# A change to a kernel

A Trainium2 kernel in raw Bass. Each change is traced through the code before it is run; then its result is given, and at the end why.

## The inputs

From the reference program:

~~~python
kernel_name = 'mk_rec_standalone_d1_rec_r8_8636de'
_drawn_inputs = setup_inputs
def setup_inputs(seed: int=0):
    np.random.seed(seed)
    _w = jnp.asarray
    def _rec_inputs():
        import jax
        import jax.numpy as jnp
        _rk = jax.random.key(seed)
        r_bottom_output = -0.000185639 + 0.999941 * jax.random.normal(jax.random.fold_in(_rk, 1), (2048, 27, 128), jnp.float32)
        return r_bottom_output
    r_bottom_output = _rec_inputs()
    def _L0_rec_setup():
        import jax, jax.numpy as jnp
        import numpy as np
        BATCH, NUM_INPUTS, EMB = (4096, 27, 128)
        TOP_SIZES = [1024, 1024, 512, 256, 1]
        INPUT_DIMS = NUM_INPUTS * (NUM_INPUTS - 1) // 2 + EMB + 1
        _TRIL_R, _TRIL_C = np.tril_indices(NUM_INPUTS, k=-1)
        key = jax.random.key(seed)
        ks = jax.random.split(key, 12)
        inp = {'bottom_output': jax.random.normal(ks[0], (BATCH, NUM_INPUTS, EMB), jnp.float32)}
        dims = [INPUT_DIMS] + TOP_SIZES
        for i in range(5):
            fan_in, fan_out = (dims[i], dims[i + 1])
            W = jax.random.normal(ks[1 + 2 * i], (fan_out, fan_in), jnp.float32) * np.sqrt(2.0 / (fan_in + fan_out))
            b = jax.random.normal(ks[2 + 2 * i], (fan_out,), jnp.float32) * np.sqrt(1.0 / fan_out)
            if i == 0:
                W = W.at[:, -1].set(0.0)
            inp[f'W{i}'] = W
            inp[f'b{i}'] = b
        return inp
    _L0_rec_all = _L0_rec_setup()
    _L0_rec_in = {k: v for k, v in _L0_rec_all.items() if k in ('W0', 'b0', 'W1', 'b1', 'W2', 'b2', 'W3', 'b3', 'W4', 'b4')}
    del _L0_rec_all
    return {'r_bottom_output': r_bottom_output, 'L0_rec_W0': _L0_rec_in['W0'], 'L0_rec_b0': _L0_rec_in['b0'], 'L0_rec_W1': _L0_rec_in['W1'], 'L0_rec_b1': _L0_rec_in['b1'], 'L0_rec_W2': _L0_rec_in['W2'], 'L0_rec_b2': _L0_rec_in['b2'], 'L0_rec_W3': _L0_rec_in['W3'], 'L0_rec_b3': _L0_rec_in['b3'], 'L0_rec_W4': _L0_rec_in['W4'], 'L0_rec_b4': _L0_rec_in['b4']}
def setup_inputs(seed=0):
    import zlib
    import numpy as np
    out = dict(_drawn_inputs(seed))
    spreads = {}
    factors = {'L0_rec_b0': 8.0, 'L0_rec_b1': 8.0, 'L0_rec_b2': 4.431}
    for name, (base, spread) in spreads.items():
        noise = np.random.default_rng([zlib.crc32(name.encode()), seed]).standard_normal(out[name].shape)
        drawn = base * np.exp(spread * noise) if base else spread * noise
        out[name] = jnp.asarray(drawn.astype(out[name].dtype))
    for name, factor in factors.items():
        out[name] = (out[name] * factor).astype(out[name].dtype)
    return out
~~~

## The kernel

This version passes the check below.

~~~python
import numpy as np
import concourse.bass as bass
from concourse import mybir
from contextlib import ExitStack
BATCH, INPUTS, EMB = 2048, 27, 128
SIZES = [1024, 1024, 512, 256]
P = 128
CHUNK = 512
CHUNKS = BATCH // CHUNK
SUB = 128
SUBS = CHUNK // SUB
GROUP = 4
QUAD = P // GROUP
SLICE_GROUPS = 8
HALF_GROUPS = SLICE_GROUPS // 2
SCOLS = SLICE_GROUPS * GROUP * INPUTS
BANK = 512
SLICES_SUB = SUB // (GROUP * SLICE_GROUPS)
SLICES = SUBS * SLICES_SUB
HALVES = 2 * SLICES
APART = (INPUTS - 1) // 2
PAIR_TILES = 3
M_TILE = INPUTS // PAIR_TILES
PAIRS_TILE = M_TILE * APART
KT0 = 1 + PAIR_TILES
ZERO_ROW = PAIRS_TILE
XSLOTS = 4
KT1, KT2, KT3 = SIZES[0] // P, SIZES[1] // P, SIZES[2] // P
MT0, MT1, MT2, MT3 = (s // P for s in SIZES)
TILES = MT0 + MT1 + MT2 + MT3
STAGE = 1024
W0_LOADS = KT0
W2_LOADS = KT2 * SIZES[2] // STAGE
W3_LOADS = 2
LOADS = W0_LOADS + W2_LOADS + W3_LOADS
assert LOADS % 2 == 0 and MT1 % 2 == 0 and SLICES % XSLOTS == 0
def pair_features():
    rows = np.full((KT0, P), -1)
    rows[0] = np.arange(EMB)
    for t in range(PAIR_TILES):
        for i in range(PAIRS_TILE):
            m, k = M_TILE * t + i // APART, 1 + i % APART
            flat = (INPUTS + 1) * m + k
            if m == INPUTS - 1:
                r, c = k - 1, k + APART
            else:
                r, c = flat // INPUTS, flat % INPUTS
            hi, lo = max(r, c), min(r, c)
            rows[1 + t, i] = EMB + hi * (hi - 1) // 2 + lo
    rows[KT0 - 1, ZERO_ROW] = EMB + INPUTS * (INPUTS - 1) // 2
    return rows
def rec_program(nc, x_t, x0_t, w0, w1, w2, w3, w4, biases, b4, out):
    f32, f32r = mybir.dt.float32, mybir.dt.float32r
    ALU = mybir.AluOpType
    ACT = mybir.ActivationFunctionType
    ctx = ExitStack()
    with ctx:
        def sb(name, shape, dt=f32):
            return ctx.enter_context(nc.sbuf_tensor(name, shape, dt))
        def sem(name):
            return ctx.enter_context(nc.semaphore(name))
        w0h, w0l = sb("w0h", [P, KT0, SIZES[0]], f32r), sb("w0l", [P, KT0, SIZES[0]], f32r)
        w1h, w1l = sb("w1h", [P, 2, KT1 * P], f32r), sb("w1l", [P, 2, KT1 * P], f32r)
        w2h, w2l = sb("w2h", [P, KT2 * SIZES[2]], f32r), sb("w2l", [P, KT2 * SIZES[2]], f32r)
        w3h, w3l = sb("w3h", [P, KT3 * SIZES[3]], f32r), sb("w3l", [P, KT3 * SIZES[3]], f32r)
        w4raw = sb("w4raw", [P, MT3, 1])
        w4s = sb("w4s", [P, MT3, 2], f32r)
        stage = sb("stage", [P, 2, STAGE])
        bias = sb("bias", [P, MT0 + MT1 + MT2 + MT3])
        bias4 = sb("bias4", [P, 1])
        ident = sb("ident", [P, P])
        xraw = sb("xraw", [P, XSLOTS, SCOLS])
        xs = sb("xs", [P, XSLOTS, 2, SLICE_GROUPS * GROUP, QUAD], f32r)
        x0raw = sb("x0raw", [P, CHUNK])
        grams2 = sb("grams2", [P, 2, SLICE_GROUPS, 2, INPUTS])
        grams = sb("grams", [P, SUB // GROUP, INPUTS])
        turned = sb("turned", [P, INPUTS, QUAD])
        sums = sb("sums", [P, INPUTS * INPUTS + APART])
        pairs = sb("pairs", [P, PAIR_TILES * PAIRS_TILE])
        featH, featL = sb("featH", [P, KT0, CHUNK], f32r), sb("featL", [P, KT0, CHUNK], f32r)
        h1h, h1l = sb("h1h", [P, MT0, CHUNK], f32r), sb("h1l", [P, MT0, CHUNK], f32r)
        h2h, h2l = sb("h2h", [P, 2, CHUNK], f32r), sb("h2l", [P, 2, CHUNK], f32r)
        act_out = sb("act_out", [P, 2, CHUNK])
        ysum = sb("ysum", [P, SUBS])
        y = sb("y", [P, CHUNKS * SUBS])
        H3 = MT0 - MT2
        work = ctx.enter_context(nc.psum_tensor("work", [P, 2, BANK], f32))
        acc = ctx.enter_context(nc.psum_tensor("acc", [P, 4, BANK], f32))
        gps = ctx.enter_context(nc.psum_tensor("gps", [P, 2, BANK], f32))
        small_in = sem("small_in")
        w_in = [sem(f"w_in{i}") for i in range(2)]
        x_in = [sem(f"x_in{i}") for i in range(XSLOTS)]
        x0_in = sem("x0_in")
        ident_zero, ident_done, pads_done, zero_done = sem("ident_zero"), sem("ident_done"), sem("pads_done"), sem("zero_done")
        w0_hi, w0_done = sem("w0_hi"), sem("w0_done")
        w_hi, w_done = sem("w_hi"), sem("w_done")
        w4_hi, w4_done = sem("w4_hi"), sem("w4_done")
        xh_done, xl_done = sem("xh_done"), sem("xl_done")
        gram_done, grams_out, half_sums = sem("gram_done"), sem("grams_out"), sem("half_sums")
        turned_done, sums_done, pairs_done = sem("turned_done"), sem("sums_done"), sem("pairs_done")
        pairs_t, pairs_hi, pairs_lo = sem("pairs_t"), sem("pairs_hi"), sem("pairs_lo")
        dense_hi, dense_done = sem("dense_hi"), sem("dense_done")
        tile_done, relu_done, hi_done, split_done = sem("tile_done"), sem("relu_done"), sem("hi_done"), sem("split_done")
        logits_done, ysum_done, y_done, out_done = sem("logits_done"), sem("ysum_done"), sem("y_done"), sem("out_done")
        def ge(eng, s, value):
            if not (isinstance(value, int) and value <= 0):
                eng.wait_ge(s, value)
        def by_sample(buf, p):
            return buf[:, p % XSLOTS, :].rearrange("p (b n) -> p b n", n=INPUTS)
        REST = LOADS - W0_LOADS
        def w23_parts(n):
            if n < W2_LOADS:
                return w2h[:, n * STAGE:(n + 1) * STAGE], w2l[:, n * STAGE:(n + 1) * STAGE], STAGE
            w, n = KT3 * SIZES[3] // W3_LOADS, n - W2_LOADS
            return w3h[:, n * w:(n + 1) * w], w3l[:, n * w:(n + 1) * w], w
        def staged(c, m):
            return 16 * (MT1 // 2 * c + (LOADS + m) // 2 + 1)
        EARLY = 2
        def nth(c, layer, m, more=True):
            if layer == 0 and m < EARLY:
                return m if isinstance(c, int) and c == 0 else TILES * c + (m - EARLY if m == 0 else m)
            first = {0: 0, 1: MT0, 2: MT0 + MT1, 3: MT0 + MT1 + MT2 + (1 if more else 0)}
            return TILES * c + first[layer] + m
        def slot(layer, m, more=True):
            return nth(0, layer, m, more) % 2 if (layer, m) != (0, 1) else 1
        FIRST_HALF = MT0 // 2
        AT_K = [0, 2, 6, KT1]
        IN_L1 = {(m, k): 4 * m + 4 + j for m in range(1, MT1 - 1) for j, k in enumerate(AT_K)}
        IN_L1.update({(0, k): 4 + j for j, k in enumerate([0, 2, 4, 6])})
        TURN_AT_K = 4
        def ahead(m):
            return range(2 * m + XSLOTS + 1, min(2 * m + XSLOTS + 3, SLICES))
        def gram_banks(first, h):
            return acc[:, 0:2, :] if first and h % 2 else gps[:, :, :]
        def pair_bank(first):
            return acc[:, 2, :] if first else gps[:, 0, :]
        block = ctx.enter_context(nc.Block())
        def interleave(on_half, on_turn, on_tile):
            for m in range(EARLY, MT0):
                on_tile(0, m)
                if m >= FIRST_HALF:
                    on_half(m - FIRST_HALF)
            for m in range(MT1):
                for k in range(KT1 + 1):
                    if (m, k) in IN_L1:
                        on_half(IN_L1[m, k])
                    if m % 2 and k == TURN_AT_K:
                        on_turn(m // 2)
                    if k == KT1 - 1:
                        on_tile(1, m)
        @block.sync
        def _(sp):
            def load_x(g, p):
                n = SLICES * g + p
                ge(sp, xl_done, n - XSLOTS + 1)
                sp.dma_start(xraw[:, p % XSLOTS, :], x_t[n, :, :]).then_inc(x_in[p % XSLOTS], 16)
            def load_x0(g):
                ge(sp, dense_done, g)
                sp.dma_start(x0raw[:, :], x0_t[g, :, :]).then_inc(x0_in, 16)
            def load_w1(c, m):
                sp.wait_ge(w_done, REST + MT1 * c + m - 1)
                sp.dma_start(stage[:, m % 2, :], w1[m, :, :]).then_inc(w_in[m % 2], 16)
            sp.dma_start(bias[:, :], biases).then_inc(small_in, 16)
            sp.dma_start(bias4[:, :], b4.to_broadcast([P, 1])).then_inc(small_in, 16)
            sp.dma_start(w4raw[:, :, :], w4).then_inc(small_in, 16)
            for p in range(SLICES):
                load_x(0, p)
                if p == 1:
                    load_x0(0)
                if p % 4 == 1:
                    n = p // 4
                    ge(sp, w0_done, n - 1)
                    sp.dma_start(stage[:, n % 2, :], w0[n, :, :]).then_inc(w_in[n % 2], 16)
            for n in range(REST):
                ge(sp, w0_done, min(n + 3, W0_LOADS))
                ge(sp, w_done, n - 1)
                src = w2[n, :, :] if n < W2_LOADS else w3[n - W2_LOADS, :, :]
                sp.dma_start(stage[:, n % 2, 0:src.shape[1]], src).then_inc(w_in[n % 2], 16)
            def body(c, more):
                if more:
                    load_x0(c + 1)
                    for p in range(XSLOTS):
                        load_x(c + 1, p)
                load_w1(c, 0)
                load_w1(c, 1)
                if more:
                    load_x(c + 1, XSLOTS)
                for m in range(MT1):
                    for p in ahead(m) if more else []:
                        load_x(c + 1, p)
                    if m + 2 < MT1:
                        load_w1(c, m + 2)
            with sp.Fori(0, CHUNKS - 1) as c:
                body(c, True)
            body(CHUNKS - 1, False)
            sp.wait_ge(y_done, CHUNKS)
            sp.dma_start(out, y[:, :]).then_inc(out_done, 16)
            sp.wait_ge(out_done, 16)
        @block.gpsimd
        def _(pool):
            pool.memset(ident[:, :], 0.0).then_inc(ident_zero, 1)
            pool.wait_ge(ident_zero, 1)
            pool.affine_select(out=ident[:, :], in_=ident[:, :], compare_op=ALU.not_equal, fill=1.0, base=0,
                               pattern=[[-1, P]], channel_multiplier=1).then_inc(ident_done, 1)
            def input_lo(g, p):
                n = SLICES * g + p
                pool.wait_ge(xh_done, n + 1)
                ge(pool, gram_done, 2 * (n - XSLOTS + 1))
                pool.tensor_tensor(xs[:, p % XSLOTS, 1, :, 0:INPUTS], by_sample(xraw, p),
                                   xs[:, p % XSLOTS, 0, :, 0:INPUTS].bitcast(f32), ALU.subtract).then_inc(xl_done, 1)
            def w1_lo(c, m):
                pool.wait_ge(w_hi, REST + MT1 * c + m + 1)
                pool.tensor_tensor(w1l[:, m % 2, :], stage[:, m % 2, :], w1h[:, m % 2, :].bitcast(f32),
                                   ALU.subtract).then_inc(w_done, 1)
            for p in range(SLICES):
                input_lo(0, p)
            for n in range(REST):
                hi, lo, cols = w23_parts(n)
                pool.wait_ge(w_hi, n + 1)
                pool.tensor_tensor(lo, stage[:, n % 2, 0:cols], hi.bitcast(f32), ALU.subtract).then_inc(w_done, 1)
            def body(c, more):
                if more:
                    for p in range(XSLOTS - 1):
                        input_lo(c + 1, p)
                w1_lo(c, 0)
                w1_lo(c, 1)
                if more:
                    input_lo(c + 1, XSLOTS - 1)
                    input_lo(c + 1, XSLOTS)
                for m in range(MT1):
                    for p in ahead(m) if more else []:
                        input_lo(c + 1, p)
                    if m + 2 < MT1:
                        w1_lo(c, m + 2)
            with pool.Fori(0, CHUNKS - 1) as c:
                body(c, True)
            body(CHUNKS - 1, False)
        @block.scalar
        def _(act):
            def grams_from_psum(g, h, first=False):
                n = HALVES * g + h
                act.wait_ge(gram_done, n + 1)
                if h % 2 == 0:
                    ge(act, half_sums, SLICES * g + h // 2 - 1)
                at = h % 2 * HALF_GROUPS
                for q in range(GROUP):
                    rows = slice(q * QUAD, (q + 1) * QUAD)
                    src = gram_banks(first, h)[rows].rearrange("p b (g t c) -> p (b g) t c", t=2, c=P)
                    last = act.activation(grams2[rows, h // 2 % 2, at:at + HALF_GROUPS, :, :],
                                          src[:, :, :, q * QUAD:q * QUAD + INPUTS], ACT.Copy)
                last.then_inc(grams_out, 1)
            def pairs_hi_part(g, s, first=False):
                act.wait_ge(pairs_t, SUBS * g + s + 1)
                dst = featH[0:PAIRS_TILE, 1:KT0, s * SUB:(s + 1) * SUB]
                src = pair_bank(first)[0:PAIRS_TILE, 0:PAIR_TILES * SUB].rearrange("p (t b) -> p t b", b=SUB)
                act.activation(dst, src, ACT.Copy).then_inc(pairs_hi, 1)
            def relu(c, layer, m, bank, more=True):
                n, row = nth(c, layer, m, more), [0, MT0, MT0 + MT1, MT0 + MT1 + MT2][layer] + m
                act.wait_ge(tile_done, n + 1)
                ge(act, split_done, n - 1)
                act.activation(act_out[:, slot(layer, m, more), :], bank, ACT.Relu, bias=bias[:, row:row + 1])\
                   .then_inc(relu_done, 1)
            def w1_hi(c, m):
                act.wait_ge(w_in[m % 2], staged(c, m))
                act.wait_ge(tile_done, nth(c, 1, m - 2) + 1 if m >= 2 else nth(c, 0, EARLY) + 1)
                act.activation(w1h[:, m % 2, :], stage[:, m % 2, :], ACT.Copy).then_inc(w_hi, 1)
            act.wait_ge(zero_done, 2)
            for h in range(HALVES):
                grams_from_psum(0, h, True)
                if h % (2 * SLICES_SUB) == 3 and h > 3:
                    pairs_hi_part(0, h // (2 * SLICES_SUB) - 1, True)
            pairs_hi_part(0, SUBS - 1, True)
            act.wait_ge(small_in, 48)
            for n in range(REST):
                hi, _, cols = w23_parts(n)
                act.wait_ge(w_in[n % 2], 16 * ((W0_LOADS + n) // 2 + 1))
                act.activation(hi, stage[:, n % 2, 0:cols], ACT.Copy).then_inc(w_hi, 1)
            def body(c, more):
                def on_half(h):
                    if more:
                        grams_from_psum(c + 1, h)
                    if h >= MT0 - FIRST_HALF + 3 and (h - MT0 + FIRST_HALF) % 4 == 3:
                        m = (h - MT0 + FIRST_HALF) // 4
                        if m + 2 < MT1:
                            w1_hi(c, m + 2)
                def on_turn(s):
                    if more:
                        pairs_hi_part(c + 1, s)
                def on_tile(layer, m):
                    relu(c, layer, m, work[:, m % 2, :])
                    if layer == 0 and m < EARLY + 2:
                        w1_hi(c, m - EARLY)
                interleave(on_half, on_turn, on_tile)
                for m in range(MT2):
                    relu(c, 2, m, acc[:, m, :])
                if more:
                    relu(c + 1, 0, 0, work[:, 0, :])
                for m in range(MT3):
                    relu(c, 3, m, acc[:, m, :], more)
                if more:
                    relu(c + 1, 0, 1, work[:, 1, :])
            for m in range(EARLY):
                relu(0, 0, m, work[:, m, :])
            with act.Fori(0, CHUNKS - 1) as c:
                body(c, True)
            body(CHUNKS - 1, False)
        @block.vector
        def _(dve):
            for i in range(XSLOTS):
                dve.memset(xs[:, i, :, :, INPUTS:].bitcast(f32), 0.0).then_inc(pads_done, 1)
            def input_hi(g, p):
                n = SLICES * g + p
                dve.wait_ge(x_in[p % XSLOTS], 16 * (SLICES // XSLOTS * g + p // XSLOTS + 1))
                ge(dve, gram_done, 2 * (n - XSLOTS + 1))
                dve.tensor_copy(xs[:, p % XSLOTS, 0, :, 0:INPUTS], by_sample(xraw, p)).then_inc(xh_done, 1)
            def dense_parts(g):
                dve.wait_ge(x0_in, 16 * (g + 1))
                dve.tensor_copy(featH[:, 0, :], x0raw[:, :]).then_inc(dense_hi, 1)
                dve.wait_ge(dense_hi, g + 1)
                dve.tensor_tensor(featL[:, 0, :], x0raw[:, :], featH[:, 0, :].bitcast(f32), ALU.subtract)\
                   .then_inc(dense_done, 1)
            def half_sum(g, p):
                n = SLICES * g + p
                dve.wait_ge(grams_out, 2 * (n + 1))
                ge(dve, turned_done, SUBS * g + p // SLICES_SUB)
                at = p % SLICES_SUB * SLICE_GROUPS
                dve.scalar_tensor_tensor(out=grams[:, at:at + SLICE_GROUPS, :], in0=grams2[:, p % 2, :, 0, :],
                                         scalar=0.5, in1=grams2[:, p % 2, :, 1, :], op0=ALU.mult, op1=ALU.add)\
                   .then_inc(half_sums, 1)
            def pair_products(g, s):
                n = SUBS * g + s
                dve.wait_ge(half_sums, SLICES_SUB * (n + 1))
                ge(dve, sums_done, 2 * n)
                dve.transpose(turned[:, :, :], grams[:, :, :].rearrange("p g m -> p m g")).then_inc(turned_done, 1)
                dve.wait_ge(turned_done, n + 1)
                ge(dve, pairs_done, n)
                full = turned[:, :, 0:INPUTS]
                dve.tensor_tensor(sums[:, 0:INPUTS * INPUTS].rearrange("p (i j) -> p i j", j=INPUTS),
                                  full, full.rearrange("p i j -> p j i"), ALU.add).then_inc(sums_done, 1)
                v = turned[:, 0, 0:APART]
                above = bass.AP(v.tensor, v.offset + APART + 1, [v.ap[0], (QUAD + 1, APART)])
                below = bass.AP(v.tensor, v.offset + QUAD * (APART + 1), [v.ap[0], (QUAD + 1, APART)])
                dve.tensor_tensor(sums[:, INPUTS * INPUTS:], above, below, ALU.add).then_inc(sums_done, 1)
                dve.wait_ge(sums_done, 2 * (n + 1))
                ge(dve, pairs_t, n)
                v = sums[:, 1:1 + APART]
                once = bass.AP(v.tensor, v.offset, [v.ap[0], (INPUTS + 1, INPUTS), (1, APART)])
                dve.tensor_copy(pairs[:, :].rearrange("p (m k) -> p m k", k=APART), once).then_inc(pairs_done, 1)
            def half_point(g, h):
                p = h // 2
                if h % 2 == 0:
                    if p + XSLOTS - 1 < SLICES:
                        input_hi(g, p + XSLOTS - 1)
                else:
                    half_sum(g, p)
                    if p % SLICES_SUB == SLICES_SUB - 1:
                        pair_products(g, p // SLICES_SUB)
            def pairs_lo_part(g, s, first=False):
                dve.wait_ge(pairs_hi, SUBS * g + s + 1)
                at = slice(s * SUB, (s + 1) * SUB)
                src = pair_bank(first)[0:PAIRS_TILE, 0:PAIR_TILES * SUB].rearrange("p (t b) -> p t b", b=SUB)
                dve.tensor_tensor(featL[0:PAIRS_TILE, 1:KT0, at], src, featH[0:PAIRS_TILE, 1:KT0, at].bitcast(f32),
                                  ALU.subtract).then_inc(pairs_lo, 1)
            def split(c, layer, m, hi, lo, more=True):
                n, full = nth(c, layer, m, more), act_out[:, slot(layer, m, more), :]
                dve.wait_ge(relu_done, n + 1)
                dve.tensor_copy(hi, full).then_inc(hi_done, 1)
                dve.wait_ge(hi_done, n + 1)
                dve.tensor_tensor(lo, full, hi.bitcast(f32), ALU.subtract).then_inc(split_done, 1)
            def w0_parts(n):
                dve.wait_ge(w_in[n % 2], 16 * (n // 2 + 1))
                dve.tensor_copy(w0h[:, n, :], stage[:, n % 2, :]).then_inc(w0_hi, 1)
                dve.wait_ge(w0_hi, n + 1)
                dve.tensor_tensor(w0l[:, n, :], stage[:, n % 2, :], w0h[:, n, :].bitcast(f32), ALU.subtract)\
                   .then_inc(w0_done, 1)
            dve.wait_ge(pads_done, XSLOTS)
            for p in range(XSLOTS - 1):
                input_hi(0, p)
            dve.memset(featH[:, KT0 - 1, :].bitcast(f32), 0.0).then_inc(zero_done, 1)
            dve.memset(featL[:, KT0 - 1, :].bitcast(f32), 0.0).then_inc(zero_done, 1)
            for h in range(HALVES):
                half_point(0, h)
                if h % (2 * SLICES_SUB) == 3 and h > 3:
                    pairs_lo_part(0, h // (2 * SLICES_SUB) - 1, True)
                if h % 8 == 6:
                    w0_parts(h // 8)
            dense_parts(0)
            dve.wait_ge(small_in, 48)
            dve.tensor_copy(w4s[:, :, 0:1], w4raw[:, :, :]).then_inc(w4_hi, 1)
            dve.wait_ge(w4_hi, 1)
            dve.tensor_tensor(w4s[:, :, 1:2], w4raw[:, :, :], w4s[:, :, 0:1].bitcast(f32), ALU.subtract)\
               .then_inc(w4_done, 1)
            pairs_lo_part(0, SUBS - 1, True)
            def body(c, more):
                def on_half(h):
                    if more:
                        half_point(c + 1, h)
                def on_turn(s):
                    if more:
                        pairs_lo_part(c + 1, s)
                def on_tile(layer, m):
                    if layer == 0:
                        split(c, 0, m, h1h[:, m, :], h1l[:, m, :])
                        if more and m < EARLY + XSLOTS - 1:
                            input_hi(c + 1, m - EARLY)
                    else:
                        split(c, 1, m, h2h[:, m % 2, :], h2l[:, m % 2, :])
                        if more and m == 0:
                            dense_parts(c + 1)
                interleave(on_half, on_turn, on_tile)
                for m in range(MT2):
                    split(c, 2, m, h1h[:, H3 + m, :], h1l[:, H3 + m, :])
                if more:
                    split(c + 1, 0, 0, h1h[:, 0, :], h1l[:, 0, :])
                for m in range(MT3):
                    split(c, 3, m, h2h[:, m, :], h2l[:, m, :], more)
                if more:
                    split(c + 1, 0, 1, h1h[:, 1, :], h1l[:, 1, :])
                dve.wait_ge(logits_done, c + 1)
                dve.tensor_reduce(ysum[:, :], acc[:, 3, 0:2 * SUBS].rearrange("p (s t) -> p s t", t=2),
                                  mybir.AxisListType.X, ALU.add).then_inc(ysum_done, 1)
                dve.wait_ge(ysum_done, c + 1)
                at = slice(c * SUBS, (c + 1) * SUBS) if isinstance(c, int) else bass.ts(c, SUBS)
                dve.tensor_scalar(y[:, at], ysum[:, :], bias4[:, 0:1], None, ALU.add).then_inc(y_done, 1)
            for m in range(EARLY):
                split(0, 0, m, h1h[:, m, :], h1l[:, m, :])
            with dve.Fori(0, CHUNKS - 1) as c:
                body(c, True)
            body(CHUNKS - 1, False)
        @block.tensor
        def _(pe):
            def product(dst, wh, wl, ah, al, start, stop):
                pe.matmul(dst, wl, ah, start=start, stop=False)
                pe.matmul(dst, wh, ah, start=False, stop=False)
                return pe.matmul(dst, wh, al, start=False, stop=stop)
            def gram_half(g, h, turned_before, first=False):
                n, p = HALVES * g + h, h // 2
                pe.wait_ge(xh_done, SLICES * g + p + 1)
                pe.wait_ge(xl_done, SLICES * g + p + 1)
                ge(pe, grams_out, n - 1 if first else n)
                if not first:
                    pe.wait_ge(pairs_lo, SUBS * g + turned_before)
                banks = gram_banks(first, h)
                for j in range(HALF_GROUPS):
                    k = h % 2 * HALF_GROUPS + j
                    four = slice(k * GROUP, (k + 1) * GROUP)
                    last = pe.matmul(banks[:, j // 2, j % 2 * 2 * P:(j % 2 + 1) * 2 * P],
                                     xs[:, p % XSLOTS, 0, four, :].rearrange("p b n -> p (b n)"),
                                     xs[:, p % XSLOTS, :, four, :].rearrange("p t b n -> p t (b n)"),
                                     start=True, stop=True)
                last.then_inc(gram_done, 1)
            def transpose_pairs(g, s, halves_before, first=False):
                pe.wait_ge(pairs_done, SUBS * g + s + 1)
                if first:
                    ge(pe, pairs_lo, s)
                else:
                    pe.wait_ge(grams_out, HALVES * g + halves_before)
                for t in range(PAIR_TILES):
                    last = pe.transpose(pair_bank(first)[0:PAIRS_TILE, t * SUB:(t + 1) * SUB],
                                        pairs[:, t * PAIRS_TILE:(t + 1) * PAIRS_TILE], ident[:, :])
                last.then_inc(pairs_t, 1)
            def layer0(c, m):
                if m == 0:
                    pe.wait_ge(dense_done, c + 1)
                    pe.wait_ge(pairs_lo, SUBS * (c + 1))
                if m >= EARLY:
                    pe.wait_ge(relu_done, nth(c, 0, m) - 1)
                cols = slice(m * P, (m + 1) * P)
                for k in range(KT0):
                    rows = slice(0, P if k == 0 else PAIRS_TILE if k < KT0 - 1 else ZERO_ROW + 1)
                    last = product(work[:, m % 2, :], w0h[rows, k, cols], w0l[rows, k, cols],
                                   featH[rows, k, :], featL[rows, k, :], k == 0, k == KT0 - 1)
                last.then_inc(tile_done, 1)
            def layer1(c, m, k):
                if k == 0:
                    pe.wait_ge(w_done, REST + MT1 * c + m + 1)
                    pe.wait_ge(relu_done, nth(c, 1, m) - 1)
                if m == 0:
                    pe.wait_ge(split_done, nth(c, 0, max(k, EARLY)) + (k >= EARLY))
                cols = slice(k * P, (k + 1) * P)
                last = product(work[:, m % 2, :], w1h[:, m % 2, cols], w1l[:, m % 2, cols],
                               h1h[:, k, :], h1l[:, k, :], k == 0, k == KT1 - 1)
                if k == KT1 - 1:
                    last.then_inc(tile_done, 1)
            def layer2(c, k, ms):
                pe.wait_ge(split_done, nth(c, 1, k) + 1)
                for m in ms:
                    cols = slice(k * SIZES[2] + m * P, k * SIZES[2] + (m + 1) * P)
                    last = product(acc[:, m, :], w2h[:, cols], w2l[:, cols], h2h[:, k % 2, :], h2l[:, k % 2, :],
                                   k == 0, k == KT2 - 1)
                    if k == KT2 - 1:
                        last.then_inc(tile_done, 1)
            def layer3(c, m, more):
                for k in range(KT3):
                    if m == 0:
                        pe.wait_ge(split_done, nth(c, 2, k) + 1)
                    cols = slice(k * SIZES[3] + m * P, k * SIZES[3] + (m + 1) * P)
                    last = product(acc[:, m, :], w3h[:, cols], w3l[:, cols], h1h[:, H3 + k, :], h1l[:, H3 + k, :],
                                   k == 0, k == KT3 - 1)
                last.then_inc(tile_done, 1)
            def layer4(c, more):
                for k in range(MT3):
                    pe.wait_ge(split_done, nth(c, 3, k, more) + 1)
                for s in range(SUBS):
                    for k in range(MT3):
                        at = slice(s * SUB, (s + 1) * SUB)
                        dst = acc[:, 3, 2 * s:2 * s + 2]
                        pe.matmul(dst, h2h[:, k, at], w4s[:, k, :], start=k == 0, stop=False)
                        last = pe.matmul(dst, h2l[:, k, at], w4s[:, k, :], start=False, stop=k == MT3 - 1)
                last.then_inc(logits_done, 1)
            pe.wait_ge(pads_done, XSLOTS)
            pe.wait_ge(ident_done, 1)
            for h in range(HALVES):
                gram_half(0, h, 0, True)
                if h % (2 * SLICES_SUB) == 3 and h > 3:
                    transpose_pairs(0, h // (2 * SLICES_SUB) - 1, 0, True)
            transpose_pairs(0, SUBS - 1, 0, True)
            pe.wait_ge(w0_done, W0_LOADS)
            pe.wait_ge(w4_done, 1)
            for m in range(EARLY):
                layer0(0, m)
            def body(c, more):
                for m in range(EARLY, MT0):
                    layer0(c, m)
                    if more and m >= FIRST_HALF:
                        gram_half(c + 1, m - FIRST_HALF, 0)
                for m in range(MT1):
                    for k in range(KT1):
                        layer1(c, m, k)
                        if more and (m, k) in IN_L1:
                            gram_half(c + 1, IN_L1[m, k], m // 2 + (m % 2 and k > TURN_AT_K))
                        if more and m % 2 and k == TURN_AT_K:
                            transpose_pairs(c + 1, m // 2, IN_L1.get((m, 2), HALVES - 1) + 1)
                    if m:
                        if m == 1:
                            pe.wait_ge(w_done, W2_LOADS)
                        layer2(c, m - 1, range(MT2 // 2))
                        if more and (m, KT1) in IN_L1:
                            gram_half(c + 1, IN_L1[m, KT1], (m + 1) // 2)
                        layer2(c, m - 1, range(MT2 // 2, MT2))
                layer2(c, KT2 - 1, range(MT2))
                if more:
                    layer0(c + 1, 0)
                pe.wait_ge(w_done, REST)
                for m in range(MT3):
                    layer3(c, m, more)
                if more:
                    layer0(c + 1, 1)
                layer4(c, more)
            with pe.Fori(0, CHUNKS - 1) as c:
                body(c, True)
            body(CHUNKS - 1, False)
def kernel(**inputs):
    import concourse.bacc as _bacc
    from concourse.bass_utils import run_bass_kernel_spmd as _run
    x = np.ascontiguousarray(inputs["r_bottom_output"])
    W = [np.ascontiguousarray(inputs[f"L0_rec_W{i}"]) for i in range(5)]
    b = [np.ascontiguousarray(inputs[f"L0_rec_b{i}"]) for i in range(5)]
    xs = x.reshape(GROUP, QUAD, CHUNKS * SUBS, INPUTS, EMB)
    x_t = xs.transpose(2, 1, 0, 3, 4).reshape(CHUNKS * SLICES, SLICE_GROUPS * GROUP * INPUTS, EMB).transpose(0, 2, 1)
    x0_t = x[:, 0, :].reshape(P, CHUNKS, SUBS, EMB).transpose(1, 3, 2, 0).reshape(CHUNKS, EMB, CHUNK)
    rows = pair_features()
    w0 = np.zeros((KT0, P, SIZES[0]), W[0].dtype)
    w0[rows >= 0] = W[0].T[rows[rows >= 0]]
    w1 = W[1].reshape(MT1, P, KT1, P).transpose(0, 3, 2, 1).reshape(MT1, P, KT1 * P)
    w2 = W[2].T.reshape(KT2, P, SIZES[2]).transpose(1, 0, 2).reshape(P, W2_LOADS, STAGE).transpose(1, 0, 2)
    w3 = W[3].T.reshape(KT3, P, SIZES[3]).transpose(1, 0, 2).reshape(P, W3_LOADS, KT3 * SIZES[3] // W3_LOADS).transpose(1, 0, 2)
    w4 = W[4].reshape(MT3, P, 1).transpose(1, 0, 2)
    biases = np.concatenate([v.reshape(-1, P) for v in b[:4]]).T
    nc = _bacc.Bacc("TRN2", target_bir_lowering=False, num_devices=1, dynamic_dma_scratch_size=1024)
    arrays = {}
    def given(name, a):
        arrays[name] = np.ascontiguousarray(a)
        return nc.dram_tensor(name, arrays[name].shape, mybir.dt.from_np(a.dtype), kind="ExternalInput").ap()
    args = [given("x_t", x_t), given("x0_t", x0_t), given("w0_t", w0), given("w1_t", w1), given("w2_t", w2),
            given("w3_t", w3), given("w4_t", w4), given("biases", biases), given("b4", b[4].reshape(1, 1))]
    out = nc.dram_tensor("out_0", (BATCH, 1), mybir.dt.float32, kind="ExternalOutput").ap()
    rec_program(nc, *args, out.rearrange("(p t) a -> p (t a)", p=P))
    r = _run(nc, [arrays], core_ids=[0])
    return r.results[0]["out_0"]
~~~

## The check

Each version is built for the chip and then run in the instruction-level simulator with its race detector on. The run must end, and the outputs must be finite and agree with the reference within bounds. A version can fail by a data race, a semaphore race, a deadlock, NaN or inf, wrong values, a read of memory that it has not written, or a refusal by the build. The simulator fills memory that was never written with NaN and refuses most reads of bytes that still belong to an earlier tile.

## Change 1, to the kernel above

~~~diff
--- before.py
+++ after.py
@@ -28,12 +28,13 @@
 KT1, KT2, KT3 = SIZES[0] // P, SIZES[1] // P, SIZES[2] // P
 MT0, MT1, MT2, MT3 = (s // P for s in SIZES)
 TILES = MT0 + MT1 + MT2 + MT3
-STAGE = 1024
+LOAD = 1024
 W0_LOADS = KT0
-W2_LOADS = KT2 * SIZES[2] // STAGE
-W3_LOADS = 2
-LOADS = W0_LOADS + W2_LOADS + W3_LOADS
-assert LOADS % 2 == 0 and MT1 % 2 == 0 and SLICES % XSLOTS == 0
+W2_LOADS = KT2 * SIZES[2] // LOAD
+REST = W2_LOADS + 1
+assert SIZES[0] == KT1 * P == KT3 * SIZES[3] == LOAD and MT1 % 2 == 0 and SLICES % XSLOTS == 0
+DVE_LO = XSLOTS - 1
+DVE_LOS = SLICES // XSLOTS
 def pair_features():
     rows = np.full((KT0, P), -1)
     rows[0] = np.arange(EMB)
@@ -65,7 +66,7 @@
         w3h, w3l = sb("w3h", [P, KT3 * SIZES[3]], f32r), sb("w3l", [P, KT3 * SIZES[3]], f32r)
         w4raw = sb("w4raw", [P, MT3, 1])
         w4s = sb("w4s", [P, MT3, 2], f32r)
-        stage = sb("stage", [P, 2, STAGE])
+        stage = sb("stage", [P, 2, LOAD])
         bias = sb("bias", [P, MT0 + MT1 + MT2 + MT3])
         bias4 = sb("bias4", [P, 1])
         ident = sb("ident", [P, P])
@@ -78,6 +79,10 @@
         sums = sb("sums", [P, INPUTS * INPUTS + APART])
         pairs = sb("pairs", [P, PAIR_TILES * PAIRS_TILE])
         featH, featL = sb("featH", [P, KT0, CHUNK], f32r), sb("featL", [P, KT0, CHUNK], f32r)
+        with nc.sbuf_tensor("w2raw", [P, W2_LOADS, LOAD], f32) as w2raw, \
+                nc.sbuf_tensor("w0raw", [P, W0_LOADS, LOAD], f32) as w0raw, \
+                nc.sbuf_tensor("w3raw", [P, LOAD], f32) as w3raw:
+            pass
         h1h, h1l = sb("h1h", [P, MT0, CHUNK], f32r), sb("h1l", [P, MT0, CHUNK], f32r)
         h2h, h2l = sb("h2h", [P, 2, CHUNK], f32r), sb("h2l", [P, 2, CHUNK], f32r)
         act_out = sb("act_out", [P, 2, CHUNK])
@@ -88,14 +93,15 @@
         acc = ctx.enter_context(nc.psum_tensor("acc", [P, 4, BANK], f32))
         gps = ctx.enter_context(nc.psum_tensor("gps", [P, 2, BANK], f32))
         small_in = sem("small_in")
+        w0_in, w23_in = [sem(f"w0_in{n}") for n in range(W0_LOADS)], [sem(f"w23_in{n}") for n in range(REST)]
         w_in = [sem(f"w_in{i}") for i in range(2)]
         x_in = [sem(f"x_in{i}") for i in range(XSLOTS)]
         x0_in = sem("x0_in")
         ident_zero, ident_done, pads_done, zero_done = sem("ident_zero"), sem("ident_done"), sem("pads_done"), sem("zero_done")
-        w0_hi, w0_done = sem("w0_hi"), sem("w0_done")
+        w0_hi, w0_first_lo, w0_lo = sem("w0_hi"), sem("w0_first_lo"), sem("w0_lo")
         w_hi, w_done = sem("w_hi"), sem("w_done")
         w4_hi, w4_done = sem("w4_hi"), sem("w4_done")
-        xh_done, xl_done = sem("xh_done"), sem("xl_done")
+        xh_done, xl_done, xl_dve = sem("xh_done"), sem("xl_done"), sem("xl_dve")
         gram_done, grams_out, half_sums = sem("gram_done"), sem("grams_out"), sem("half_sums")
         turned_done, sums_done, pairs_done = sem("turned_done"), sem("sums_done"), sem("pairs_done")
         pairs_t, pairs_hi, pairs_lo = sem("pairs_t"), sem("pairs_hi"), sem("pairs_lo")
@@ -107,14 +113,22 @@
                 eng.wait_ge(s, value)
         def by_sample(buf, p):
             return buf[:, p % XSLOTS, :].rearrange("p (b n) -> p b n", n=INPUTS)
-        REST = LOADS - W0_LOADS
+        def raw_w23(n):
+            return w2raw[:, n, :] if n < W2_LOADS else w3raw[:, :]
         def w23_parts(n):
             if n < W2_LOADS:
-                return w2h[:, n * STAGE:(n + 1) * STAGE], w2l[:, n * STAGE:(n + 1) * STAGE], STAGE
-            w, n = KT3 * SIZES[3] // W3_LOADS, n - W2_LOADS
-            return w3h[:, n * w:(n + 1) * w], w3l[:, n * w:(n + 1) * w], w
+                return w2h[:, n * LOAD:(n + 1) * LOAD], w2l[:, n * LOAD:(n + 1) * LOAD]
+            return w3h[:, :], w3l[:, :]
+        def wait_lo(eng, g, p):
+            if isinstance(g, int) and g == 0:
+                if p % XSLOTS == DVE_LO:
+                    eng.wait_ge(xl_dve, p // XSLOTS + 1)
+                else:
+                    eng.wait_ge(xl_done, p - p // XSLOTS + 1)
+            else:
+                eng.wait_ge(xl_done, SLICES * g + p + 1 - DVE_LOS)
         def staged(c, m):
-            return 16 * (MT1 // 2 * c + (LOADS + m) // 2 + 1)
+            return 16 * (MT1 // 2 * c + m // 2 + 1)
         EARLY = 2
         def nth(c, layer, m, more=True):
             if layer == 0 and m < EARLY:
@@ -152,7 +166,10 @@
         def _(sp):
             def load_x(g, p):
                 n = SLICES * g + p
-                ge(sp, xl_done, n - XSLOTS + 1)
+                if not isinstance(g, int) and p < XSLOTS:
+                    sp.wait_ge(xl_done, n + 1 - XSLOTS - DVE_LOS + 1)
+                elif n >= XSLOTS:
+                    wait_lo(sp, g, p - XSLOTS)
                 sp.dma_start(xraw[:, p % XSLOTS, :], x_t[n, :, :]).then_inc(x_in[p % XSLOTS], 16)
             def load_x0(g):
                 ge(sp, dense_done, g)
@@ -160,22 +177,18 @@
             def load_w1(c, m):
                 sp.wait_ge(w_done, REST + MT1 * c + m - 1)
                 sp.dma_start(stage[:, m % 2, :], w1[m, :, :]).then_inc(w_in[m % 2], 16)
+            load_x(0, 0)
+            sp.dma_start(w4raw[:, :, :], w4).then_inc(small_in, 16)
             sp.dma_start(bias[:, :], biases).then_inc(small_in, 16)
             sp.dma_start(bias4[:, :], b4.to_broadcast([P, 1])).then_inc(small_in, 16)
-            sp.dma_start(w4raw[:, :, :], w4).then_inc(small_in, 16)
-            for p in range(SLICES):
+            for p in range(1, SLICES):
                 load_x(0, p)
-                if p == 1:
-                    load_x0(0)
-                if p % 4 == 1:
-                    n = p // 4
-                    ge(sp, w0_done, n - 1)
-                    sp.dma_start(stage[:, n % 2, :], w0[n, :, :]).then_inc(w_in[n % 2], 16)
+                if p % 2 == 1 and p // 2 >= 2 and p // 2 - 2 < W0_LOADS:
+                    n = p // 2 - 2
+                    sp.dma_start(w0raw[:, n, :], w0[n, :, :]).then_inc(w0_in[n], 16)
+            load_x0(0)
             for n in range(REST):
-                ge(sp, w0_done, min(n + 3, W0_LOADS))
-                ge(sp, w_done, n - 1)
-                src = w2[n, :, :] if n < W2_LOADS else w3[n - W2_LOADS, :, :]
-                sp.dma_start(stage[:, n % 2, 0:src.shape[1]], src).then_inc(w_in[n % 2], 16)
+                sp.dma_start(raw_w23(n), w2[n, :, :] if n < W2_LOADS else w3).then_inc(w23_in[n], 16)
             def body(c, more):
                 if more:
                     load_x0(c + 1)
@@ -212,12 +225,20 @@
                 pool.wait_ge(w_hi, REST + MT1 * c + m + 1)
                 pool.tensor_tensor(w1l[:, m % 2, :], stage[:, m % 2, :], w1h[:, m % 2, :].bitcast(f32),
                                    ALU.subtract).then_inc(w_done, 1)
+            def w0_lo_part(n):
+                pool.wait_ge(w0_hi, n + 1)
+                pool.tensor_tensor(w0l[:, n, :], w0raw[:, n, :], w0h[:, n, :].bitcast(f32), ALU.subtract)\
+                    .then_inc(w0_lo, 1)
             for p in range(SLICES):
-                input_lo(0, p)
+                if p % XSLOTS != DVE_LO:
+                    input_lo(0, p)
+                elif p // XSLOTS >= 2:
+                    w0_lo_part(p // XSLOTS - 1)
+            w0_lo_part(W0_LOADS - 1)
             for n in range(REST):
-                hi, lo, cols = w23_parts(n)
+                hi, lo = w23_parts(n)
                 pool.wait_ge(w_hi, n + 1)
-                pool.tensor_tensor(lo, stage[:, n % 2, 0:cols], hi.bitcast(f32), ALU.subtract).then_inc(w_done, 1)
+                pool.tensor_tensor(lo, raw_w23(n), hi.bitcast(f32), ALU.subtract).then_inc(w_done, 1)
             def body(c, more):
                 if more:
                     for p in range(XSLOTS - 1):
@@ -260,21 +281,25 @@
                 ge(act, split_done, n - 1)
                 act.activation(act_out[:, slot(layer, m, more), :], bank, ACT.Relu, bias=bias[:, row:row + 1])\
                    .then_inc(relu_done, 1)
+            def w23_hi(n):
+                act.wait_ge(w23_in[n], 16)
+                act.activation(w23_parts(n)[0], raw_w23(n), ACT.Copy).then_inc(w_hi, 1)
             def w1_hi(c, m):
                 act.wait_ge(w_in[m % 2], staged(c, m))
                 act.wait_ge(tile_done, nth(c, 1, m - 2) + 1 if m >= 2 else nth(c, 0, EARLY) + 1)
                 act.activation(w1h[:, m % 2, :], stage[:, m % 2, :], ACT.Copy).then_inc(w_hi, 1)
+            act.wait_ge(small_in, 48)
+            act.activation(w4s[:, :, 0:1], w4raw[:, :, :], ACT.Copy).then_inc(w4_hi, 1)
             act.wait_ge(zero_done, 2)
             for h in range(HALVES):
                 grams_from_psum(0, h, True)
                 if h % (2 * SLICES_SUB) == 3 and h > 3:
                     pairs_hi_part(0, h // (2 * SLICES_SUB) - 1, True)
+            w23_hi(0)
+            w23_hi(1)
             pairs_hi_part(0, SUBS - 1, True)
-            act.wait_ge(small_in, 48)
-            for n in range(REST):
-                hi, _, cols = w23_parts(n)
-                act.wait_ge(w_in[n % 2], 16 * ((W0_LOADS + n) // 2 + 1))
-                act.activation(hi, stage[:, n % 2, 0:cols], ACT.Copy).then_inc(w_hi, 1)
+            for n in range(2, REST):
+                w23_hi(n)
             def body(c, more):
                 def on_half(h):
                     if more:
@@ -367,26 +392,31 @@
                 dve.tensor_copy(hi, full).then_inc(hi_done, 1)
                 dve.wait_ge(hi_done, n + 1)
                 dve.tensor_tensor(lo, full, hi.bitcast(f32), ALU.subtract).then_inc(split_done, 1)
-            def w0_parts(n):
-                dve.wait_ge(w_in[n % 2], 16 * (n // 2 + 1))
-                dve.tensor_copy(w0h[:, n, :], stage[:, n % 2, :]).then_inc(w0_hi, 1)
-                dve.wait_ge(w0_hi, n + 1)
-                dve.tensor_tensor(w0l[:, n, :], stage[:, n % 2, :], w0h[:, n, :].bitcast(f32), ALU.subtract)\
-                   .then_inc(w0_done, 1)
+            def first_input_lo(p):
+                dve.wait_ge(xh_done, p + 1)
+                dve.tensor_tensor(xs[:, DVE_LO, 1, :, 0:INPUTS], by_sample(xraw, p),
+                                  xs[:, DVE_LO, 0, :, 0:INPUTS].bitcast(f32), ALU.subtract).then_inc(xl_dve, 1)
+            def w0_hi_part(n):
+                dve.wait_ge(w0_in[n], 16)
+                dve.tensor_copy(w0h[:, n, :], w0raw[:, n, :]).then_inc(w0_hi, 1)
+            dve.memset(featH[:, KT0 - 1, :].bitcast(f32), 0.0).then_inc(zero_done, 1)
+            dve.memset(featL[:, KT0 - 1, :].bitcast(f32), 0.0).then_inc(zero_done, 1)
             dve.wait_ge(pads_done, XSLOTS)
+            dve.wait_ge(zero_done, 2)
             for p in range(XSLOTS - 1):
                 input_hi(0, p)
-            dve.memset(featH[:, KT0 - 1, :].bitcast(f32), 0.0).then_inc(zero_done, 1)
-            dve.memset(featL[:, KT0 - 1, :].bitcast(f32), 0.0).then_inc(zero_done, 1)
             for h in range(HALVES):
                 half_point(0, h)
+                if h % 2 == 0 and (h // 2 + XSLOTS - 1) % XSLOTS == DVE_LO and h // 2 + XSLOTS - 1 < SLICES:
+                    first_input_lo(h // 2 + XSLOTS - 1)
                 if h % (2 * SLICES_SUB) == 3 and h > 3:
                     pairs_lo_part(0, h // (2 * SLICES_SUB) - 1, True)
-                if h % 8 == 6:
-                    w0_parts(h // 8)
+                if h % 4 == 2 and h // 4 >= 2 and h // 4 - 2 < W0_LOADS:
+                    w0_hi_part(h // 4 - 2)
+            dve.wait_ge(w0_hi, 1)
+            dve.tensor_tensor(w0l[:, 0, :], w0raw[:, 0, :], w0h[:, 0, :].bitcast(f32), ALU.subtract)\
+               .then_inc(w0_first_lo, 1)
             dense_parts(0)
-            dve.wait_ge(small_in, 48)
-            dve.tensor_copy(w4s[:, :, 0:1], w4raw[:, :, :]).then_inc(w4_hi, 1)
             dve.wait_ge(w4_hi, 1)
             dve.tensor_tensor(w4s[:, :, 1:2], w4raw[:, :, :], w4s[:, :, 0:1].bitcast(f32), ALU.subtract)\
                .then_inc(w4_done, 1)
@@ -400,6 +430,7 @@
                         pairs_lo_part(c + 1, s)
                 def on_tile(layer, m):
                     if layer == 0:
+                        dve.wait_ge(w_done, m // 2 + 1)
                         split(c, 0, m, h1h[:, m, :], h1l[:, m, :])
                         if more and m < EARLY + XSLOTS - 1:
                             input_hi(c + 1, m - EARLY)
@@ -422,6 +453,8 @@
                 dve.wait_ge(ysum_done, c + 1)
                 at = slice(c * SUBS, (c + 1) * SUBS) if isinstance(c, int) else bass.ts(c, SUBS)
                 dve.tensor_scalar(y[:, at], ysum[:, :], bias4[:, 0:1], None, ALU.add).then_inc(y_done, 1)
+            dve.wait_ge(w0_lo, W0_LOADS - 1)
+            dve.wait_ge(w_done, 1)
             for m in range(EARLY):
                 split(0, 0, m, h1h[:, m, :], h1l[:, m, :])
             with dve.Fori(0, CHUNKS - 1) as c:
@@ -436,7 +469,7 @@
             def gram_half(g, h, turned_before, first=False):
                 n, p = HALVES * g + h, h // 2
                 pe.wait_ge(xh_done, SLICES * g + p + 1)
-                pe.wait_ge(xl_done, SLICES * g + p + 1)
+                wait_lo(pe, g, p)
                 ge(pe, grams_out, n - 1 if first else n)
                 if not first:
                     pe.wait_ge(pairs_lo, SUBS * g + turned_before)
@@ -515,7 +548,8 @@
                 if h % (2 * SLICES_SUB) == 3 and h > 3:
                     transpose_pairs(0, h // (2 * SLICES_SUB) - 1, 0, True)
             transpose_pairs(0, SUBS - 1, 0, True)
-            pe.wait_ge(w0_done, W0_LOADS)
+            pe.wait_ge(w0_first_lo, 1)
+            pe.wait_ge(w0_lo, W0_LOADS - 1)
             pe.wait_ge(w4_done, 1)
             for m in range(EARLY):
                 layer0(0, m)
@@ -563,8 +597,8 @@
     w0 = np.zeros((KT0, P, SIZES[0]), W[0].dtype)
     w0[rows >= 0] = W[0].T[rows[rows >= 0]]
     w1 = W[1].reshape(MT1, P, KT1, P).transpose(0, 3, 2, 1).reshape(MT1, P, KT1 * P)
-    w2 = W[2].T.reshape(KT2, P, SIZES[2]).transpose(1, 0, 2).reshape(P, W2_LOADS, STAGE).transpose(1, 0, 2)
-    w3 = W[3].T.reshape(KT3, P, SIZES[3]).transpose(1, 0, 2).reshape(P, W3_LOADS, KT3 * SIZES[3] // W3_LOADS).transpose(1, 0, 2)
+    w2 = W[2].T.reshape(KT2, P, SIZES[2]).transpose(1, 0, 2).reshape(P, W2_LOADS, LOAD).transpose(1, 0, 2)
+    w3 = W[3].T.reshape(KT3, P, SIZES[3]).transpose(1, 0, 2).reshape(P, KT3 * SIZES[3])
     w4 = W[4].reshape(MT3, P, 1).transpose(1, 0, 2)
     biases = np.concatenate([v.reshape(-1, P) for v in b[:4]]).T
     nc = _bacc.Bacc("TRN2", target_bir_lowering=False, num_devices=1, dynamic_dma_scratch_size=1024)
~~~

### Trace

1. The hunks in order.
 - Constants: `LOAD` replaces `STAGE`, `REST = W2_LOADS + 1` = 5, `DVE_LO` = 3, `DVE_LOS` = 4.
 - `w2raw`, `w0raw`, `w3raw` are allocated and released just before `h1h`.
 - Semaphores: `w0_in[4]`, `w23_in[5]`, `w0_first_lo`, `w0_lo`, `xl_dve` are new; `w0_done` is gone.
 - Helpers `raw_w23`, `w23_parts`, `wait_lo`, `staged` are new or altered.
 - SP: new waits for `xraw`, new order of loads, weights into the raw tensors.
 - Pool: skips slices 3, 7, 11, 15 of chunk 0 and takes w0 low parts 1 to 3.
 - ACT: `w4s` high part, and `w23_hi` around the last `pairs_hi_part`.
 - DVE: `first_input_lo`, `w0_hi_part`, moved zero memsets, new `w_done` and `w0_lo` waits.
 - PE: `wait_lo`, `w0_first_lo`, `w0_lo`. Host: w3 becomes [128, 1024].

2. Shapes and names. `W2_LOADS` = 8*512/1024 = 4. The assert reads 1024 == 1024 == 4*256 == 1024 and holds. `w3` is now one [P, 1024] access that matches `w3raw[:, :]`. Both callers of `w23_parts` unpack two values. No remaining line names `STAGE`, `LOADS`, `W3_LOADS` or `w0_done`.

3. The overlay. The raw tensors take 16384 + 16384 + 4096 = 36864 bytes per partition. They are released in reverse order, and then `h1h` (16384), `h1l` (16384) and `h2h` (4096) are allocated. With stack placement `h1h` lies on `w2raw`, `h1l` on `w0raw`, `h2h` on `w3raw`. The peak does not rise, since the h tensors follow to at least the same height. The question is whether any h write can meet a raw read.

4. `h1h[:, m]` covers 2048 bytes, so m = 0, 1 lie on `w2raw` load 0, m = 2, 3 on load 1, m = 6, 7 on load 3. The prologue has `dve.wait_ge(w_done, 1)` before tiles 0 and 1. In the body `dve.wait_ge(w_done, m // 2 + 1)` gives 2 for m = 2 and 4 for m = 7. Pool's increment n follows its own read of `raw_w23(n)`, and it waited for `w_hi` n+1, hence for ACT's read, which waited for the DMA. This closes for every m.

5. `h1l[:, m]` lies on `w0raw` load m//2. `dve.wait_ge(w0_lo, W0_LOADS - 1)` covers Pool's reads of 1, 2, 3, and each Pool part waited on `w0_hi`. Load 0 is read by DVE itself into `w0l[:, 0, :]`. PE waits on `w0_first_lo` before tile 0, and the split of tile 0 waits on `relu_done`, which waits on `tile_done`. So completion, not just issue, comes first.

6. `h2h` on `w3raw`: its first write is split(0, 1, 0), after a layer-1 tile for which PE waited `w_done` >= 5 + 0 + 0 + 1 = 6. Value 5 is the w3 low part. Closed.

7. Low halves of x in chunk 0. Pool increments `xl_done` for 12 slices, DVE increments `xl_dve` for 4. `wait_lo` at p = 0, 2, 4, 14 asks `xl_done` 1, 3, 4, 12, which equal the counts of Pool slices through p. At p = 3, 15 it asks `xl_dve` 1, 4. Later chunks ask 16g + p + 1 - 4; for g = 1, p = 0 that is 13. All right.

8. `first_input_lo` runs at h = 0, 8, 16, 24 for p = 3, 7, 11, 15, directly after `input_hi` of that slice. That copy waits for `gram_done` >= 2(p - 3), so the old low half in slot 3 has been read by PE. The wait on `xh_done` p + 1 supplies the same-engine order that the Trainium skill, on the Vector engine, says the drain does not give.

9. Loads of later chunks wait 16g + p - 6 for p < `XSLOTS`. For g = 1: 10, 11, 12 for p = 0, 1, 2, which are slices 12, 13, 14. At p = 3 the value is 13, so the load waits for input_lo(1, 0). Does that protect slice 15, read by DVE? input_lo(1, 0) needs `xh_done` 17, whose copy follows split(0, 0, 2); that follows PE tile 2, after PE waited `xl_dve` 4. Yes. For g = 2, p = 3 the value is 29, against 28 from earlier chunks, which again needs input_lo(g, 0); the bound is stricter than needed.

10. Does this stricter bound form a cycle? SP stands before load_x(1, 3) and before both w1 loads. input_lo(1, 0) needs load_x(1, 0), already issued, and input_hi(1, 0), after split of tile 2. ACT issues relu for tile 2 before `w1_hi(c, 0)`, so nothing there needs the w1 loads. Pool has input_lo(c + 1, 0) first in its body, and its prologue ends without w1. No cycle; chunk g = 2 runs the same.

11. Prologue cycles. SP loads w0 n = 0..3 after slices 5, 7, 9, 11; DVE reads them at h = 10, 14, 18, 22. Slice 11's load needs low half 7, made at h = 8. Pool's w0 part 1 stands after input_lo(10) and needs `w0_hi` 2 from h = 14; DVE gets there with grams of slice 6, whose low half Pool finished earlier. Part 2 stands after slice 14 (h = 22) and needs h = 18; part 3 needs h = 22. ACT's `w23_hi(0)` and `(1)` wait only on DMAs that SP issues after slice 15, whose load needs low half 11 (h = 16). All progress.

12. Small inputs. ACT waits `small_in` 48 for all three transfers, then writes `w4s` column 0; DVE's `w4_hi` wait precedes its reads of `w4raw` and `w4s`. This also carries order for `bias4`, though DVE's own wait was removed. PE waits `w4_done`. The zero memsets finish before `zero_done` 2, awaited by DVE and ACT.

13. `stage` now serves w1 only. `staged` gives 16 for (0, 0) and (0, 1), 32 for m = 2, 80 for (1, 0): four loads per slot per chunk. `load_w1` m = 0 of chunk 1 waits 5 + 8 - 1 = 12, after the low part of m = 6. Matches. Each semaphore has one incrementing engine or is raised by SP's DMAs alone. The new operations are SBUF copies and subtractions, legal for DVE, Pool and ACT.

14. Weighing. No fault was found. The riskiest access is the `h1h`/`h1l` write over `w2raw`/`w0raw`, closed by `dve.wait_ge(w_done, m // 2 + 1)` and `dve.wait_ge(w0_lo, W0_LOADS - 1)`. The remaining doubt is the allocator's placement of released tensors, which is not printed. The forecast is a pass.

Verdict before the run: it passes the check (chance of passing: 86 in 100).

### Result

The version passed the check.

## Why change 1 passed

A near version deadlocked:

~~~text
DeadlockException: Deadlock detected!
simulate(): machine quiescent with 6 timeline(s) still parked — deadlock:
  Core 0: PL waits for DVE, DVE waits for ACT, ACT waits for PE, PE waits for PL.
  The program has branches, so an instruction said to be still to come may never run.
  Core 0: PL is stuck at I-324 (TensorTensor, kernel.py:234): w0_hi (Sem121) is 1 and must be >= 2. DVE I-1382 (TensorCopy, kernel.py:399) would add 1, but comes 4 instructions after I-1376, where DVE is stuck; 2 more instructions would add to it.
[cut]
~~~

From that version to this one:

~~~diff
--- before.py
+++ after.py
@@ -226,12 +226,14 @@
                 pool.tensor_tensor(w1l[:, m % 2, :], stage[:, m % 2, :], w1h[:, m % 2, :].bitcast(f32),
                                    ALU.subtract).then_inc(w_done, 1)
+            def w0_lo_part(n):
+                pool.wait_ge(w0_hi, n + 1)
+                pool.tensor_tensor(w0l[:, n, :], w0raw[:, n, :], w0h[:, n, :].bitcast(f32), ALU.subtract)\
+                    .then_inc(w0_lo, 1)
             for p in range(SLICES):
                 if p % XSLOTS != DVE_LO:
                     input_lo(0, p)
-                elif p > DVE_LO:
-                    n = p // XSLOTS
-                    pool.wait_ge(w0_hi, n + 1)
-                    pool.tensor_tensor(w0l[:, n, :], w0raw[:, n, :], w0h[:, n, :].bitcast(f32), ALU.subtract)\
-                        .then_inc(w0_lo, 1)
+                elif p // XSLOTS >= 2:
+                    w0_lo_part(p // XSLOTS - 1)
+            w0_lo_part(W0_LOADS - 1)
             for n in range(REST):
                 hi, lo = w23_parts(n)
@@ -410,6 +412,6 @@
                 if h % (2 * SLICES_SUB) == 3 and h > 3:
                     pairs_lo_part(0, h // (2 * SLICES_SUB) - 1, True)
-                if h % 4 == 2 and h > 10 and h // 4 - 3 < W0_LOADS:
-                    w0_hi_part(h // 4 - 3)
+                if h % 4 == 2 and h // 4 >= 2 and h // 4 - 2 < W0_LOADS:
+                    w0_hi_part(h // 4 - 2)
             dve.wait_ge(w0_hi, 1)
             dve.tensor_tensor(w0l[:, 0, :], w0raw[:, 0, :], w0h[:, 0, :].bitcast(f32), ALU.subtract)\
~~~

The most fragile place is chunk 0's prologue. Pool now makes w0 low parts between x low halves, and the pipeline needs those low halves to reach the w0 high copies.

This version places each part late enough. `elif p // XSLOTS >= 2: w0_lo_part(p // XSLOTS - 1)` puts part 1 at p = 11, after `input_lo(0, 10)`. It needs `w0_hi` 2, which DVE adds at h = 14 after the half sum of slice 6. Pool's low half 10 already needs the `input_hi` of that same h = 14. Part 2, at p = 15, needs h = 18. Part 3 comes after every low half and needs h = 22.

In the near version Pool at p = 7 waited for `w0_hi` 2, while DVE's `h > 10` and `h // 4 - 3` put that copy at h = 18. The message shows Pool stuck with `w0_hi` at 1, the value after h = 14. By the code DVE was then stuck at h = 17, in the half sum of slice 8; the message has it waiting for ACT, 4 instructions before the h = 18 copy. That needs ACT's evacuation, then PE's grams of slice 8, then `xl_done` 7. Pool had made only six low halves (0, 1, 2, 4, 5, 6), and slice 8 stood behind its wait.

The rule comes from the code and the message: a queue runs in order, so a wait must not precede the work its own increment depends on.

The trace in hindsight. The forecast was right, and step 11 decided it: it ran the w0 parts against h and the slices, and its numbers recount correctly (loads after slices 5, 7, 9, 11; copies at h = 10, 14, 18, 22). One detail of step 2 is false: "Both callers of `w23_parts` unpack two values" holds only for Pool, while ACT takes `w23_parts(n)[0]`. Nothing rests on it, since the function does return two values. Step 3 rested on a guess, "With stack placement `h1h` lies on `w2raw`", because the allocator is not printed. The pass shows no detected fault in that overlay but does not confirm the addresses. The waits named in steps 4 to 6 order the writes if the tensors overlap as step 3 lays them out. The pass also settles, for the simulator, the stricter `load_x` bound examined in steps 9 and 10. A chip run is not run.

To carry over. When work is inserted into an engine's in-order prologue, check for each new wait which iteration of the other engine adds the awaited increment, and whether reaching that iteration needs anything queued behind the wait.
